# A change to a kernel

A Trainium2 kernel in raw Bass. Each change is traced through the code before it is run; then its result is given, and at the end why.

## The inputs

From the reference program:

~~~python
kernel_name = 'mk_xattn_ffn_d4_seqx_r8_367e93'
~~~

The reference program's inputs, by name, type and shape:

~~~text
x: float32 [4, 512, 128]
ctx_1024: float32 [4, 77, 128]
mask_BxS2_bf1: bool [4, 77]
mask_Bx1xSxS2_fk1: float32 [4, 1, 512, 77]
mask_BxS2_bk0: bool [4, 77]
L0_xattn_Wq: float32 [128, 128]
L0_xattn_bq: float32 [128]
L0_xattn_Wk: float32 [128, 128]
L0_xattn_bk: float32 [128]
L0_xattn_Wv: float32 [128, 128]
L0_xattn_bv: float32 [128]
L0_xattn_Wo: float32 [128, 128]
L0_xattn_bo: float32 [128]
L0_ffn_Wg: float32 [128, 8]
L0_ffn_gamma: float32 [8, 128]
L0_ffn_beta: float32 [8, 128]
L0_ffn_W1: float32 [8, 128, 512]
L0_ffn_b1: float32 [8, 512]
L0_ffn_W2: float32 [8, 512, 128]
L0_ffn_b2: float32 [8, 128]
L1_xattn_ln_x_g: float32 [128]
L1_xattn_ln_x_b: float32 [128]
L1_xattn_ln_l_g: float32 [128]
L1_xattn_ln_l_b: float32 [128]
L1_xattn_qn_g: float32 [64]
L1_xattn_kn_g: float32 [64]
L1_xattn_Wq: float32 [128, 1024]
L1_xattn_Wkv: float32 [128, 2048]
L1_xattn_Wout: float32 [1024, 128]
L1_xattn_bout: float32 [128]
L1_ffn_router_w: float32 [8, 128]
L1_ffn_actor_w1: float32 [50, 128]
L1_ffn_actor_b1: float32 [50]
L1_ffn_actor_w2: float32 [6, 50]
L1_ffn_actor_b2: float32 [6]
L1_ffn_gate_w: float32 [8, 336, 128]
L1_ffn_up_w: float32 [8, 336, 128]
L1_ffn_down_w: float32 [8, 128, 336]
L2_xattn_wq: float32 [128, 128]
L2_xattn_bq: float32 [128]
L2_xattn_wk: float32 [128, 128]
L2_xattn_bk: float32 [128]
L2_xattn_wv: float32 [128, 128]
L2_xattn_bv: float32 [128]
L2_xattn_wo: float32 [128, 128]
L2_xattn_bo: float32 [128]
L2_ffn_P_w: float32 [64, 128]
L2_ffn_U1: float32 [12, 64]
L2_ffn_U2: float32 [12, 64]
L2_ffn_U3: float32 [12, 64]
L2_ffn_W1: float32 [12, 512, 128]
L2_ffn_W2: float32 [12, 128, 512]
L2_ffn_b2: float32 [12, 128]
L3_xattn_ln_gamma: float32 [128]
L3_xattn_ln_beta: float32 [128]
L3_xattn_Wq: float32 [128, 512]
L3_xattn_Wkv: float32 [128, 1024]
L3_xattn_Wout: float32 [512, 128]
L3_ffn_router_w: float32 [128, 8]
L3_ffn_router_b: float32 [8]
L3_ffn_sw1: float32 [128, 256]
L3_ffn_sb1: float32 [256]
L3_ffn_sw2: float32 [256, 128]
L3_ffn_sb2: float32 [128]
L3_ffn_rw1: float32 [8, 128, 256]
L3_ffn_rb1: float32 [8, 256]
L3_ffn_rw2: float32 [8, 256, 128]
L3_ffn_rb2: float32 [8, 128]
~~~

## The kernel

This version passes the check below. Parts that the changes do not touch are left out, as marked.

~~~python
from contextlib import ExitStack
import concourse.bass as bass
from concourse import mybir
F32 = mybir.dt.float32
F32R = mybir.dt.float32r
U8 = mybir.dt.uint8
U32 = mybir.dt.uint32
ALU = mybir.AluOpType
ACT = mybir.ActivationFunctionType
AX = mybir.AxisListType
P = 128
BATCH, SEQ, KEYS = 4, 512, 77
TILES = BATCH * SEQ // P
TPB = SEQ // P
HALVES = 2
NORM_EPS = 1e-5
VECS = {}
for _name, _n in (("L0_bq", 1), ("L0_bk", 1), ("L2_bq", 1), ("L2_bk", 1), ("L1_xg", 1), ("L1_xb", 1), ("L1_lg", 1), ("L1_lb", 1), ("L1_qg", 1),
                  ("L1_kg", 1), ("L1f_b1", 1), ("L3_g", 1), ("L3_b", 1)):
    VECS[_name] = (sum(n for _, n in VECS.values()), _n)
NVEC = sum(n for _, n in VECS.values())
ROWS = ["L0_bv", "L0_bo", "L1_bout", "L2_bv", "L2_bo", "L3f_rb", "L1f_b2"]
class Core:
# ... lines 24 to 29 stand in the diff
        self.vecs = self.sb(ctx, "vecs", [P, NVEC])
        self.rows = self.sb(ctx, "rows", [P, len(ROWS), P])
        self.ctxT = self.sb(ctx, "ctxT", [P, BATCH, KEYS])
        self.head16 = self.sb(ctx, "head16", [P, 16])
        self.pairsum = self.sb(ctx, "pairsum", [P, P])
        self.one = self.sb(ctx, "one", [P, 1])
        self.count12 = self.sb(ctx, "count12", [P, 12])
    def sb(self, ctx, name, shape, dt=F32):
        return ctx.enter_context(self.nc.sbuf_tensor(f"sb_{name}", shape, dt))
    def sem(self, name):
        return self.nc.alloc_semaphore(name)
# ... lines 41 to 43 left out
    def pair(self, name):
        return [self.sem(f"{name}{u}") for u in range(HALVES)]
    def vec(self, name, i=0):
        at = VECS[name][0] + i
# ... lines 48 to 50 left out
def split_product(pe, out, stationary, moving, start=True, stop=True):
    (sh, sl), (mh, ml) = stationary, moving
    pe.matmul(out, sl, mh, start=start, stop=False)
    pe.matmul(out, sh, ml, start=False, stop=False)
    return pe.matmul(out, sh, mh, start=False, stop=stop)
class InOrder:
    def __init__(self, eng, sem):
        self.eng, self.sem, self.n = eng, sem, 0
# ... lines 59 to 61 left out
        self.eng.wait_ge(self.sem, base + self.n)
def bcast(ap, dims):
    for i, d in enumerate(dims):
        if d is not None:
            ap = ap.unsqueeze(i + 1)
    shape = [ap.shape[0]] + [s if d is None else d for d, s in zip(dims, ap.shape[1:])]
    return ap.broadcast_to(shape)
def constants(c, early):
    nc, d = c.nc, c.dram
    loaded, built, vecs_in, ident_ready = c.sem("loaded"), c.sem("built"), c.sem("vecs_in"), c.sem("ident_ready")
    counts = c.ctx.enter_context(nc.sbuf_tensor("counts", [P, 12], mybir.dt.int32))
    made = LatentContext(c, early)
    with nc.Block() as block:
        @block.sync
        def _(sp):
            sp.dma_start(c.resid[:], d["x"]).then_inc(loaded, 16)
            sp.dma_start(c.rows[:], d["rows"]).then_inc(loaded, 16)
            sp.dma_start(c.ctxT[:], d["ctxT"]).then_inc(loaded, 16)
            sp.wait_ge(loaded, 48)
        @block.gpsimd
        def _(pool):
# ... lines 83 to 97 left out
            pool.engine_nop().then_inc(ident_ready, 1)
            made.gpsimd(pool)
        @block.tensor
        def _(pe):
            pe.wait_ge(ident_ready, 1)
            made.tensor(pe)
        @block.scalar
        def _(act):
            made.sync(act)
            act.dma_start(c.vecs[:], d["vecs"]).then_inc(vecs_in, 16)
            made.scalar(act, vecs_in)
        @block.vector
        def _(dve):
            dve.wait_ge(ident_ready, 1)
            made.vector(dve, vecs_in)
    return made
class Norm:
    def __init__(self, c, ctx, tag, inner_eps=None, gain=None, shift=None, banks=0, split=False):
        self.c, self.split, self.inner_eps, self.gain, self.shift = c, split, inner_eps, gain, shift
        self.banks = c.ps[:, banks:banks + HALVES, :]
        self.stats = c.sb(ctx, f"{tag}_stats", [P, TILES, 6])
        self.mean = c.sb(ctx, f"{tag}_mean", [P, TILES])
# ... lines 120 to 124 left out
        self.bias = c.sb(ctx, f"{tag}_bias", [P, TILES])
# ... lines 126 to 132 left out
            self.high, self.low = (c.sb(ctx, f"{tag}_norm_{n}", [P, TILES * P], F32R) for n in ("high", "low"))
            self.parted = c.sem(f"{tag}_norm_parted")
    def vector(self, dve, parts=BATCH, between=None):
        c, step = self.c, InOrder(dve, self.order)
# ... lines 137 to 140 left out
        half, gap, spread = (self.work[:, i, :] for i in range(3))
# ... lines 142 to 147 left out
        step(dve.scalar_tensor_tensor(out=self.var[:], in0=gap, scalar=0.25, in1=spread, op0=ALU.mult, op1=ALU.add))
# ... lines 149 to 151 left out
        if self.inner_eps is not None:
            step(dve.tensor_tensor(half, self.var[:], self.rstd[:], ALU.mult))
            step(dve.tensor_tensor(half, half, self.rstd[:], ALU.mult))
            dve.tensor_scalar(spread, half, self.inner_eps, None, ALU.add).then_inc(self.var_ready, 1)
# ... lines 156 to 159 left out
        dve.scalar_tensor_tensor(out=self.bias[:], in0=self.mean[:], scalar=-1.0, in1=scale[:], op0=ALU.mult, op1=ALU.mult).then_inc(self.scaled, 1)
# ... lines 161 to 169 left out
        self.step = step
        for b in range(parts if self.split else 0):
            self.part(dve, b)
    def part(self, dve, b):
        self.wait(dve, b)
        at = slice(b * SEQ, (b + 1) * SEQ)
        self.step(dve.tensor_copy(self.high[:, at], self.c.normT[:, at]))
        dve.tensor_tensor(self.low[:, at], self.c.normT[:, at], self.high[:, at], ALU.subtract).then_inc(self.parted, 1)
    def tensor(self, pe):
        for b in range(BATCH):
            pe.wait_ge(self.staged[b % HALVES], b // HALVES + 1)
            if b >= HALVES:
                pe.wait_ge(self.ready, b - HALVES + 1)
            for t in range(TPB):
                last = pe.transpose(self.banks[:, b % HALVES, t * P:(t + 1) * P], self.stage[:, b % HALVES, t, :], self.c.ident[:])
            last.then_inc(self.turned, 1)
# ... lines 186 to 208 left out
    def wait(self, eng, b=BATCH - 1):
        eng.wait_ge(self.ready, b + 1)
    def wait_parts(self, eng, b=BATCH - 1):
        eng.wait_ge(self.parted, b + 1)
    def parts(self, a, e):
        return self.high[:, a:e], self.low[:, a:e]
def cross_attention(c, tag, H, D, score_scale, mask, **norm_args):
    nc, ps = c.nc, c.ps
    FB = H * D // P
# ... lines 218 to 221 left out
    PROBS = TPB
    biased = FB == 1
    with ExitStack() as ctx:
# ... lines 225 to 231 left out
        prob, top = c.sb(ctx, f"{tag}_prob", [P, PROBS, H * KEYS]), c.sb(ctx, f"{tag}_top", [P, HALVES, H])
# ... lines 233 to 238 left out
        norm = Norm(c, ctx, tag, banks=3 if FB == 1 else 2, **norm_args)
        w_in, mask_in, order, prepared, bias_added = (c.sem(f"{tag}_{n}") for n in ("w_in", "mask_in", "order", "prepared", "bias_added"))
        k_done, kT_ready, kdiag_ready, v_done, v_clear, v_ready, v_placed = (c.sem(f"{tag}_{n}") for n in (
            "k_done", "kT_ready", "kdiag_ready", "v_done", "v_clear", "v_ready", "v_placed"))
        q_done, q_ready, scored, masked, shifted, exped = (c.sem(f"{tag}_{n}") for n in (
            "q_done", "q_ready", "scored", "masked", "shifted", "exped"))
# ... lines 245 to 248 left out
        if FB == 1:
            K_AT, V_AT, TURN = (0,), Y, 3
# ... lines 251 to 253 left out
        else:
            K_AT, V_AT, TURN = (0, 1, 4, 5), (0, 1, 4, 5), 2
# ... lines 256 to 262 left out
            def _(sp):
                for sb, name in ((wk, "wk"), (wv, "wv"), (wq, "wq"), (wo, "wo")):
                    sp.dma_start(sb[:], c.dram[f"{tag}_{name}"]).then_inc(w_in, 16)
                if mask is not None:
                    sp.dma_start((masks if keep is None else keep)[:], c.dram[f"{tag}_mask"]).then_inc(mask_in, 16)
# ... lines 268 to 510 left out
class TopK:
    def __init__(self, c, ctx, tag, width, k, tiles=TILES):
        self.c, self.width, self.k, self.tiles = c, width, k, tiles
        self.top = c.sb(ctx, f"{tag}_top", [P, tiles, 8])
# ... lines 515 to 531 left out
    def spread(self, dve, step, weights, out):
        self.mark(dve, step)
        self.weigh(dve, step, weights)
        self.collect(dve, step, out)
# ... lines 536 to 542 left out
class Softmax:
    def __init__(self, c, ctx, tag, n, tiles=TILES):
# ... lines 545 to 547 left out
        self.shifted, self.exped = c.sem(f"{tag}_rows_shifted"), c.sem(f"{tag}_rows_exped")
    def vector(self, dve, step, rows, lead=None):
        if lead is None:
            step(dve.tensor_reduce(self.lead[:], rows, AX.X, ALU.max))
            lead = self.lead[:]
        self.shift(dve, rows, lead)
        self.divide(dve, step)
    def shift(self, dve, rows, lead):
        dve.tensor_tensor(self.exps[:], rows, bcast(lead, [None, self.n]), ALU.subtract).then_inc(self.shifted, 1)
# ... lines 557 to 561 left out
    def scalar(self, act):
        act.wait_ge(self.shifted, 1)
        act.activation(self.exps[:], self.exps[:], ACT.Exp).then_inc(self.exped, 1)
class TopTwo:
    E, FIRST = 8, 0
    def __init__(self, c, ctx, norm):
        self.c, self.norm = c, norm
        self.wg = c.sb(ctx, "L0f_wg", [P, self.E])
# ... lines 570 to 576 stand in the diff
    def sync(self, sp):
        sp.dma_start(self.wg[:], self.c.dram["L0f_wg"]).then_inc(self.w_in, 16)
    def tensor(self, pe):
        pe.wait_ge(self.w_in, 16)
        for n in range(TILES):
            last = pe.matmul(self.c.ps[:, 7, n * self.E:(n + 1) * self.E], self.c.normT[:, n * P:(n + 1) * P], self.wg[:], start=True, stop=True)
        last.then_inc(self.scored, 1)
    def scalar(self, act):
        self.soft.scalar(act)
    def vector(self, dve):
        c, norm, step = self.c, self.norm, InOrder(dve, self.order)
        dve.wait_ge(self.scored, 1)
        step(dve.tensor_tensor(self.rows[:], c.ps[:, 7, 0:TILES * self.E].rearrange("p (n e) -> p n e", n=TILES),
                               bcast(norm.std2[:], [None, self.E]), ALU.mult))
        self.top.find(dve, step, self.rows)
        self.soft.vector(dve, step, self.top.top[:, :, 0:2], self.top.top[:, :, 0])
# ... lines 593 to 602 stand in the diff
    def __init__(self, c, ctx, norm):
        self.c = c
        self.wr = c.sb(ctx, "L1f_wr", [P, self.E])
# ... lines 606 to 608 left out
        self.rows = c.sb(ctx, "L1f_rows", [P, TILES, self.E])
        self.choice = c.sb(ctx, "L1f_choice", [P, TILES, 8])
        self.keep = c.sb(ctx, "L1f_keep", [P, TILES, self.E])
        self.weight = c.sb(ctx, "L1f_weight", [P, TILES, self.E])
        self.top = TopK(c, ctx, "L1f", self.E, self.E)
        self.pick = TopK(c, ctx, "L1f_pick", 8, 1)
        self.soft = Softmax(c, ctx, "L1f", self.E)
        self.w_in, self.scored, self.order = c.sem("L1f_wr_in"), c.sem("L1f_scored"), c.sem("L1f_route_order")
        self.hid_done, self.hid_ready = c.sem("L1f_actor_done"), c.sem("L1f_actor_ready")
    def sync(self, sp):
        for sb, name in ((self.wr, "L1f_wr"), (self.a1, "L1f_a1"), (self.a2, "L1f_a2")):
            sp.dma_start(sb[:], self.c.dram[name]).then_inc(self.w_in, 16)
    def tensor(self, pe):
        c = self.c
        pe.wait_ge(self.w_in, 48)
        for n in range(TILES):
            last = pe.matmul(c.ps[:, 7, n * self.E:(n + 1) * self.E], c.normT[:, n * P:(n + 1) * P], self.wr[:], start=True, stop=True)
        last.then_inc(self.scored, 1)
        for b in range(BATCH):
            pe.matmul(c.ps[0:self.HID, b, :], self.a1[:], c.normT[:, b * SEQ:(b + 1) * SEQ], start=True, stop=True).then_inc(self.hid_done, 1)
        pe.wait_ge(self.hid_ready, BATCH)
        for n in range(TILES):
            last = pe.matmul(c.ps[:, 6, n * 8:n * 8 + self.KMAX], self.hid[:, n * P:(n + 1) * P], self.a2[:], start=True, stop=True)
        last.then_inc(self.scored, 1)
    def scalar(self, act):
        for b in range(BATCH):
            act.wait_ge(self.hid_done, b + 1)
            act.activation(self.hid[:, b * SEQ:(b + 1) * SEQ], self.c.ps[0:self.HID, b, :], ACT.Gelu_apprx_tanh,
                           bias=self.c.vec("L1f_b1")[0:self.HID]).then_inc(self.hid_ready, 1)
        self.soft.scalar(act)
    def vector(self, dve):
        c, step = self.c, InOrder(dve, self.order)
# ... lines 641 to 651 left out
        step(dve.tensor_tensor(self.keep[:], bcast(c.count12[:, 0:self.E], [TILES, None]),
                               bcast(self.pick.placef[:, :, 0], [None, self.E]), ALU.is_le))
        step(dve.tensor_tensor(self.keep[:], self.keep[:], self.top.top[:], ALU.mult))
        self.top.spread(dve, step, self.keep[:], self.weight[:])
class TopProbs:
    E, FIRST = 9, 1
    def __init__(self, c, ctx, norm):
# ... lines 659 to 665 stand in the diff
    def sync(self, sp):
        sp.dma_start(self.wr[:], self.c.dram["L3f_wr"]).then_inc(self.w_in, 16)
    def tensor(self, pe):
        pe.wait_ge(self.w_in, 16)
        for n in range(TILES):
            last = pe.matmul(self.c.ps[:, 7, n * 8:(n + 1) * 8], self.c.normT[:, n * P:(n + 1) * P], self.wr[:], start=True, stop=True)
        last.then_inc(self.scored, 1)
    def scalar(self, act):
# ... lines 674 to 686 stand in the diff
    W1 = 2 * R * F if gated else R * F
    GAIN, SHIFT = W1 + F, W1 + F + 1
    PACKED = {"relu": SHIFT + 1, "gelu": W1 + F, "swiglu": W1}[kind]
    SLOTS = F if gated else 4
    YBANK = 6 if gated else 4
    func = {"relu": ACT.Relu, "gelu": ACT.Gelu, "swiglu": ACT.Silu}[kind]
    with ExitStack() as ctx:
        norm = Norm(c, ctx, tag, inner_eps, banks=6, split=True)
        route = router_kind(c, ctx, norm)
        E = route.E
        PAIRS = E // HALVES
        tail_expert = E % HALVES
        w1 = c.sb(ctx, f"{tag}_w1", [P, HALVES, PACKED])
        w2 = c.sb(ctx, f"{tag}_w2", [R, HALVES, F, P])
        hid = c.sb(ctx, f"{tag}_hidden", [R, HALVES, F, SEQ])
        w1g = c.sb(ctx, f"{tag}_w1g", [P, HALVES, W1]) if folded else w1
        high, low = (c.sb(ctx, f"{tag}_w1_{n}", [P, HALVES, W1], F32R) for n in ("high", "low"))
        b1 = c.sb(ctx, f"{tag}_b1", [P, HALVES, F]) if folded else None
        gate = c.sb(ctx, f"{tag}_gate", [R, F, SEQ]) if gated else None
        w_in = c.pair(f"{tag}_w_in")
        hid_done, gate_ready, hid_ready = (c.sem(f"{tag}_{n}") for n in ("hid_done", "gate_ready", "hid_ready"))
        out_done, out_added = c.sem(f"{tag}_out_done"), c.pair(f"{tag}_out_added")
        parted, part_order, shift_done, shift_ready = (c.sem(f"{tag}_{n}") for n in ("w1_parted", "w1_part_order", "shift_done", "shift_ready"))
        if not gated:
            b2 = c.sb(ctx, f"{tag}_b2", [E, P])
            weightT = c.sb(ctx, f"{tag}_weightT", [E, SEQ])
            b2_in, wT_done, wT_ready, b2_done, b2_added = (c.sem(f"{tag}_{n}") for n in ("b2_in", "wT_done", "wT_ready", "b2_done", "b2_added"))
        routed = c.sem(f"{tag}_routed")
        MM = 2 if gated else 1
        def steps(eng, make, use, bias=lambda i: None):
            def run(q, us, after, bias=lambda i: None):
                at = [(q, u, b) for u in us for b in range(BATCH)]
# ... lines 719 to 728 left out
        with nc.Block() as block:
            @block.sync
            def _(sp):
                def load(e, u):
                    sp.dma_start(w1[:, u, :], c.dram[f"{tag}_{'gu' if gated else 'w1'}"][bass.ds(e, 1)].rearrange(
                        "e d g f -> (e d) (g f)" if gated else "e d f -> (e d) f")).then_inc(w_in[u], 16)
                    sp.dma_start(w2[:, u], c.dram[f"{tag}_{'dn' if gated else 'w2'}"][bass.ds(e, 1)].rearrange(
                        "e r f d -> (e r) f d")).then_inc(w_in[u], 16)
# ... lines 737 to 749 left out
            def _(pool):
                def part(q, u):
                    e, x = q * HALVES + u, w1[:, u, 0:W1]
                    pool.wait_ge(w_in[u], q * 32 + 32)
                    gain = (w1[:, u, GAIN:GAIN + 1] if folded else c.one[:]).broadcast_to([P, W1])
                    if folded:
                        pool.tensor_tensor(w1g[:, u, :], x, gain, ALU.mult)
                    pool.tensor_tensor(high[:, u, :], x, gain, ALU.mult).then_inc(part_order, 1)
                    pool.wait_ge(part_order, e + 1)
                    pool.tensor_tensor(low[:, u, :], w1g[:, u, 0:W1], high[:, u, :], ALU.subtract).then_inc(parted, 1)
                with pool.Fori(0, PAIRS) as q:
                    for u in range(HALVES):
                        part(q, u)
                if tail_expert:
                    part(PAIRS, 0)
            @block.tensor
            def _(pe):
                norm.tensor(pe)
                def hidden(q, u, b):
# ... lines 769 to 782 left out
                    for f in range(F):
                        slot = (b * F + f) % SLOTS
                        for m in range(MM):
                            at = slice((m * F + f) * R, (m * F + f + 1) * R)
                            split_product(pe, ps[0:R, m * SLOTS + slot, :], (high[:, u, at], low[:, u, at]),
                                          norm.parts(b * SEQ, (b + 1) * SEQ)).then_inc(hid_done, 1)
                def result(q, u, b):
                    s = (q * HALVES + u) * BATCH + b
                    pe.wait_ge(hid_ready, s * F + F)
                    pe.wait_ge(out_added[b % 2], (q * HALVES + u) * (BATCH // 2) + b // 2 + 1)
                    for t in range(TPB):
                        for f in range(F):
                            last = pe.matmul(ps[:, YBANK + b % 2, t * P:(t + 1) * P], hid[:, b % 2, f, t * P:(t + 1) * P],
                                             w2[:, u, f, :], start=(f == 0), stop=(f == F - 1))
                    last.then_inc(out_done, 1)
# ... lines 798 to 826 left out
            def _(act):
                norm.scalar(act)
                def activate(q, u, b):
                    e = q * HALVES + u
                    s = e * BATCH + b
                    if folded and b == 0:
                        act.wait_ge(shift_ready, e + 1)
                    for f in range(F):
                        slot = (b * F + f) % SLOTS
                        act.wait_ge(hid_done, (s * F + f) * MM + 1)
                        if gated:
                            act.activation(gate[:, f, :], ps[0:R, slot, :], func).then_inc(gate_ready, 1)
                        else:
                            bias = b1[:, u, f:f + 1] if folded else w1[:, u, W1 + f:W1 + f + 1]
                            act.activation(hid[:, b % 2, f, :], ps[0:R, slot, :], func, bias=bias).then_inc(hid_ready, 1)
                def bias(i):
# ... lines 843 to 852 left out
            def _(dve):
                norm.vector(dve)
                flat = route.weight[:].rearrange("p n e -> p (n e)")
                def add(q, u, b):
                    e = q * HALVES + u
                    s = e * BATCH + b
                    dve.wait_ge(out_done, s + 1)
# ... lines 860 to 868 left out
                def finish_hidden(q, u, b):
                    e = q * HALVES + u
                    s = e * BATCH + b
                    if folded and b == 0:
                        dve.wait_ge(shift_done, e + 1)
                        dve.tensor_tensor(b1[:, u, :], ps[:, 6, 0:F], w1[:, u, W1:W1 + F], ALU.add).then_inc(shift_ready, 1)
                    for f in range(F if gated else 0):
                        dve.wait_ge(gate_ready, s * F + f + 1)
                        dve.wait_ge(hid_done, (s * F + f) * MM + 2)
                        dve.tensor_tensor(hid[:, b % 2, f, :], gate[:, f, :], ps[0:R, SLOTS + f, :], ALU.mult).then_inc(hid_ready, 1)
                biased = [0]
                def bias(i):
# ... lines 881 to 887 left out
                def results_may_come():
                    for h in range(2):
                        dve.engine_nop().then_inc(out_added[h], 1)
# ... lines 891 to 894 left out
                dve.engine_nop().then_inc(routed, 1)
# ... lines 896 to 899 left out
                else:
                    steps(dve, finish_hidden, add, bias)
                for h in range(2):
# ... lines 903 to 908 stand in the diff
        sb = lambda name, shape, dt=F32: c.sb(ctx, f"L1_{name}", shape, dt)
        self.cT, self.cT_high, self.cT_low = sb("cT", [P, BATCH * KEYS]), sb("cT_high", [P, BATCH * KEYS], F32R), sb("cT_low", [P, BATCH * KEYS], F32R)
        self.barred, self.barredT = sb("barred", [P, BATCH, KEYS + 1], F32R), sb("barredT", [KEYS, BATCH])
# ... lines 912 to 916 left out
        sem = lambda name: c.sem(f"L1_{name}")
        self.ctx_in, self.keep_in, self.order, self.prepared = sem("ctx_in"), sem("keep_in"), sem("corder"), sem("prepared")
        self.var_ready, self.std_ready, self.staged, self.turned, self.ready = (sem(n) for n in ("cvar_ready", "cstd_ready", "cstaged", "cturned", "ctx_ready"))
    def sync(self, sp):
        sp.dma_start(self.cx[:], self.c.dram["ctx"]).then_inc(self.ctx_in, 16)
        sp.dma_start(self.keep[:], self.c.dram["keep_L1"]).then_inc(self.keep_in, 16)
        sp.dma_start(self.keepT[:], self.c.dram["keep_L1T"]).then_inc(self.keep_in, 16)
# ... lines 924 to 927 left out
    def tensor(self, pe):
        pe.wait_ge(self.staged, 1)
        for b in range(BATCH):
            last = pe.transpose(self.c.ps[:, 0, b * KEYS:(b + 1) * KEYS], self.stage[:, b, :], self.c.ident[0:KEYS, 0:KEYS])
        last.then_inc(self.turned, 1)
    def scalar(self, act, vecs_in):
        act.wait_ge(self.var_ready, 1)
        act.activation(self.work[:, 4, :], self.work[:, 3, :], ACT.Sqrt).then_inc(self.std_ready, 1)
        act.wait_ge(vecs_in, 16)
        act.wait_ge(self.turned, 1)
        act.activation(self.cT[:], self.c.ps[:, 0, 0:BATCH * KEYS], ACT.Identity, bias=self.c.vec("L1_xb"), scale=self.c.vec("L1_xg")).then_inc(self.ready, 1)
    def vector(self, dve, vecs_in):
        step = InOrder(dve, self.order)
# ... lines 941 to 944 left out
        half, gap, spread, var, std, mean = (self.work[:, i, :] for i in range(6))
# ... lines 946 to 951 left out
        dve.scalar_tensor_tensor(out=var, in0=gap, scalar=0.25, in1=spread, op0=ALU.mult, op1=ALU.add).then_inc(self.var_ready, 1)
# ... lines 953 to 971 left out
def latent_attention(c, made):
    nc, ps = c.nc, c.ps
    PAIRS, D, CTX = 8, 64, KEYS + 1
    CHUNKS = TPB + 1
# ... lines 976 to 988 left out
    with ExitStack() as ctx:
        norm = Norm(c, ctx, "L1", inner_eps=1e-5, gain=c.vec("L1_lg"), shift=c.vec("L1_lb"), split=True)
        w_all, wv, wo = c.sb(ctx, "L1_w_all", [P, PAIRS, 2, P]), c.sb(ctx, "L1_wv", [P, PAIRS, P]), c.sb(ctx, "L1_wo", [P, PAIRS, P])
        w_high, w_low = (c.sb(ctx, f"L1_w_{n}", [P, PAIRS, 2, P], F32R) for n in ("high", "low"))
# ... lines 993 to 996 left out
        kc_raw, kc_sq, kc_inv = (c.sb(ctx, f"L1_kc_{n}", [P, BATCH * KEYS]) for n in ("raw", "sq", "inv"))
        kc_high, kc_low = (c.sb(ctx, f"L1_kc_{n}", [P, 2, BATCH, CTX], F32R) for n in ("high", "low"))
# ... lines 999 to 1001 left out
        probT, total = c.sb(ctx, "L1_probT", [P, CHUNKS, 2, SEQ]), c.sb(ctx, "L1_total", [P, 2, 2, SEQ])
        rsum, mixedT = c.sb(ctx, "L1_rsum", [P, SEQ]), c.sb(ctx, "L1_mixedT", [P, SEQ])
        first_in, w_in, out_in, w_parted, padded = (c.sem(f"L1_{n}") for n in ("first_in", "w_in", "out_in", "w_parted", "padded"))
# ... lines 1005 to 1012 left out
        added = c.pair("L1_added")
        HEAD = [slice(0, D), slice(D, 2 * D)]
        O, SIDE = ps[:, 6, :], 7
# ... lines 1016 to 1031 left out
            def _(sp):
                weights = c.dram["L1_w"].rearrange("j p w f -> p j w f")
                sp.dma_start(w_all[:, 0:1], weights[:, 0:1, 0:2]).then_inc(first_in, 16)
                sp.dma_start(wv[:], weights[:, :, 2]).then_inc(out_in, 16)
                sp.dma_start(w_all[:, 1:], weights[:, 1:, 0:2]).then_inc(w_in, 16)
                sp.dma_start(wo[:], c.dram["L1_wo"].rearrange("j p d -> p j d")).then_inc(out_in, 16)
# ... lines 1038 to 1469 left out
def mixture_addressed(c):
    nc, ps, tag = c.nc, c.ps, "L2f"
    L, HID, ADDR, K = 12, 512, 64, 3
    FB = HID // P
    TRIO, TRIOS = 3, L // 3
    BANKS = 4
    TURN = 4
    with ExitStack() as ctx:
        norm = Norm(c, ctx, tag, banks=6, split=True)
        pw, um = c.sb(ctx, "L2f_pw", [P, ADDR]), c.sb(ctx, "L2f_u", [ADDR, 3 * L])
        addr = c.sb(ctx, "L2f_addr", [ADDR, TILES * P])
        weightT = addr[0:L]
        rows = c.sb(ctx, "L2f_rows", [P, 3, TILES, L])
        weight = c.sb(ctx, "L2f_weight", [P, 3, TILES, L])
        LATER = 2 * TILES
        top, later_top = TopK(c, ctx, "L2f", L, K), TopK(c, ctx, "L2f_later", L, K, LATER)
        soft, later_soft = Softmax(c, ctx, "L2f", K), Softmax(c, ctx, "L2f_later", K, LATER)
        w1, w2 = c.sb(ctx, "L2f_w1", [P, HALVES, HID]), c.sb(ctx, "L2f_w2", [P, FB, TRIO * P])
        w1_high, w1_low = (c.sb(ctx, f"L2f_w1_{n}", [P, HALVES, HID], F32R) for n in ("high", "low"))
        w2_high, w2_low = (c.sb(ctx, f"L2f_w2_{n}", [P, HALVES, FB, TRIO * P], F32R) for n in ("high", "low"))
        hidT_high, hidT_low = (c.sb(ctx, f"L2f_hidT_{n}", [P, FB, TILES * P], F32R) for n in ("high", "low"))
        hid = c.sb(ctx, "L2f_hid", [P, TILES, HID])
        b2 = c.sb(ctx, "L2f_b2", [L, P])
# ... lines 1493 to 1498 left out
        w1_parted, w2_parted, part_order, high_ready = (c.sem(f"L2f_{n}") for n in ("w1_parted", "w2_parted", "part_order", "high_ready"))
# ... lines 1500 to 1503 left out
        SIDE = 6
        def turned_block(n):
            return ps[:, TURN + n % 2, :].rearrange("p (f t) -> p f t", f=FB)
        with nc.Block() as block:
# ... lines 1508 to 1628 left out
            def _(dve):
# ... lines 1630 to 1643 left out
                def take_turned(n):
                    dve.wait_ge(high_ready, n + 1)
                    at = slice(n * P, (n + 1) * P)
# ... lines 1647 to 1679 left out
                dve.engine_nop().then_inc(third_ready, 1)
# ... lines 1681 to 1686 left out
                for n in range(TILES):
                    if n in multiply_biases:
# ... lines 1689 to 1691 left out
                        dve.tensor_tensor(x, ps[:, SIDE + b % 2, :].rearrange("p (t d) -> p t d", t=TPB), x, ALU.add).then_inc(b2_added, 1)
# ... lines 1693 to 1697 left out
                for i in range(BANKS):
                    dve.engine_nop().then_inc(second_added[i], 1)
# ... lines 1700 to 1713 left out
                            ins.then_inc(second_added[n % BANKS], 1)
                for i in range(BANKS):
                    dve.wait_ge(second_added[i], TRIOS * (TILES // BANKS) + 1)
# ... lines 1717 to 1733 stand in the diff
            step()
            c.retire(taken)
            if step is steps[2]:
                early.close()
        stored = c.sem("stored")
        with nc.Block() as block:
            @block.sync
            def _(sp):
                sp.dma_start(out, c.resid[:]).then_inc(stored, 16)
                sp.wait_ge(stored, 16)
def laid_out(i):
# ... lines 1745 to 1748 left out
    b1 = np.zeros((P, 1), np.float32)
# ... lines 1750 to 1756 left out
    rows = np.zeros((len(ROWS), P), np.float32)
    for n, k in enumerate(["L0_xattn_bv", "L0_xattn_bo", "L1_xattn_bout", "L2_xattn_bv", "L2_xattn_bo", "L3_ffn_router_b", "L1_ffn_actor_b2"]):
        rows[n, :a[k].size] = a[k]
    E = 8
    packed = lambda w, b, *more: np.concatenate([w, b.reshape(len(b), -1, P).transpose(0, 2, 1), *(m[:, :, None] for m in more)], 2)
    both = lambda n: np.concatenate([a[f"L3_ffn_s{n}"][None], a[f"L3_ffn_r{n}"]])
    ctx = a["ctx_1024"]
    got = {
        "x": a["x"].reshape(TILES, P, P).transpose(1, 0, 2),
        "vecs": np.concatenate([vecs[k] for k in VECS], 1),
        "rows": np.broadcast_to(rows, (P, *rows.shape)),
        "ctxT": ctx.transpose(2, 0, 1),
        "ctx": ctx.transpose(1, 0, 2),
        **{f"L0_w{n}": a[f"L0_xattn_W{n}"].T for n in "qkv"}, "L0_wo": a["L0_xattn_Wo"].T[:, None],
        **{f"L2_w{n}": a[f"L2_xattn_w{n}"].T for n in "qkv"}, "L2_wo": a["L2_xattn_wo"].T[:, None],
# ... lines 1772 to 1778 stand in the diff
        "L1f_wr": a["L1_ffn_router_w"].T, "L1f_a1": a["L1_ffn_actor_w1"].T, "L1f_a2": a["L1_ffn_actor_w2"].T,
        "L1f_gu": np.stack([a["L1_ffn_gate_w"].transpose(0, 2, 1), a["L1_ffn_up_w"].transpose(0, 2, 1)], 2),
        "L1f_dn": a["L1_ffn_down_w"].transpose(0, 2, 1).reshape(E, 3, 112, P).transpose(0, 2, 1, 3),
        "L2f_pw": a["L2_ffn_P_w"].T, "L2f_u": np.concatenate([a[f"L2_ffn_U{n}"] for n in (1, 2, 3)]).T,
        "L2f_w1": a["L2_ffn_W1"].transpose(0, 2, 1),
# ... lines 1784 to 1790 stand in the diff
def kernel(**inputs):
    import concourse.bacc as bacc
    from concourse.bass_utils import run_bass_kernel_spmd
    arrays = laid_out(inputs)
    nc = bacc.Bacc("TRN2", target_bir_lowering=False, num_devices=1)
    dram = {k: nc.dram_tensor(k, v.shape, mybir.dt.from_np(v.dtype), kind="ExternalInput").ap() for k, v in arrays.items()}
# ... lines 1797 to 1800 left out
~~~

## The check

Each version is built for the chip and then run in the instruction-level simulator with its race detector on. The run must end, and the outputs must be finite and agree with the reference within bounds. A version can fail by a data race, a semaphore race, a deadlock, NaN or inf, wrong values, a read of memory that it has not written, or a refusal by the build. The simulator fills memory that was never written with NaN and refuses most reads of bytes that still belong to an earlier tile.

## Change 1, to the kernel above

~~~diff
--- before.py
+++ after.py
@@ -24,6 +24,7 @@
     def __init__(self, nc, ctx, dram, layers):
         self.nc, self.ctx, self.dram, self.layers = nc, ctx, dram, layers
         self.ps = ctx.enter_context(nc.psum_tensor("banks", [P, 8, 512], F32))
+        self.spread = {tag: nc.dram_tensor(f"spread_{tag}", (P, P), F32).ap() for tag in ("L0f", "L3f")}
         self.resid = self.sb(ctx, "resid", [P, TILES, P])
         self.normT = self.sb(ctx, "normT", [P, TILES * P])
         self.ident = self.sb(ctx, "ident", [P, P])
@@ -570,7 +571,7 @@
         self.rows = c.sb(ctx, "L0f_rows", [P, TILES, self.E])
         self.weight = c.sb(ctx, "L0f_weight", [P, TILES, self.E])
         self.total = c.sb(ctx, "L0f_total", [P, TILES])
-        self.own = c.sb(ctx, "L0f_own", [P, TILES, P])
+        self.own = c.sb(ctx, "L0f_own", [P, P])
         self.top = TopK(c, ctx, "L0f", self.E, 2)
         self.soft = Softmax(c, ctx, "L0f", 2)
         self.w_in, self.scored, self.order = c.sem("L0f_wg_in"), c.sem("L0f_scored"), c.sem("L0f_route_order")
@@ -593,10 +594,11 @@
         self.top.spread(dve, step, self.soft.exps[:], self.weight[:])
         step(dve.tensor_reduce(self.total[:], self.weight[:], AX.X, ALU.add))
         step(dve.tensor_tensor(self.total[:], self.total[:], norm.rstd[:], ALU.mult))
-        for n in range(TILES):
-            last = dve.tensor_scalar(self.own[:, n, :], c.resid[:, n, :], norm.mean[:, n:n + 1], self.total[:, n:n + 1], ALU.subtract, ALU.mult)
-        step(last)
-        step(dve.tensor_tensor(c.resid[:], c.resid[:], self.own[:], ALU.add))
+        self.step = step
+    def add_own(self, dve, n):
+        c, norm = self.c, self.norm
+        self.step(dve.tensor_scalar(self.own[:], c.resid[:, n, :], norm.mean[:, n:n + 1], self.total[:, n:n + 1], ALU.subtract, ALU.mult))
+        self.step(dve.tensor_tensor(c.resid[:, n, :], c.resid[:, n, :], self.own[:], ALU.add))
 class Sampled:
     E, FIRST = 8, 0
     HID, KMAX = 50, 6
@@ -659,7 +661,7 @@
         self.c = c
         self.wr = c.sb(ctx, "L3f_wr", [P, 8])
         self.rows = c.sb(ctx, "L3f_rows", [P, TILES, 8])
-        self.weight = c.sb(ctx, "L3f_weight", [P, TILES, 9])
+        self.weight = c.sb(ctx, "L3f_weight", [P, TILES, 8])
         self.top = TopK(c, ctx, "L3f", 8, 2)
         self.soft = Softmax(c, ctx, "L3f", 8)
         self.w_in, self.scored, self.order = c.sem("L3f_wr_in"), c.sem("L3f_scored"), c.sem("L3f_route_order")
@@ -674,13 +676,12 @@
         self.soft.scalar(act)
     def vector(self, dve):
         c, step = self.c, InOrder(dve, self.order)
-        step(dve.memset(self.weight[:], 1.0))
         dve.wait_ge(self.scored, 1)
         step(dve.tensor_tensor(self.rows[:], c.ps[:, 7, 0:TILES * 8].rearrange("p (n e) -> p n e", n=TILES),
                                bcast(c.row("L3f_rb")[:, 0:8], [TILES, None]), ALU.add))
         self.soft.vector(dve, step, self.rows[:])
         self.top.find(dve, step, self.soft.exps)
-        self.top.spread(dve, step, self.top.top[:, :, 0:2], self.weight[:, :, 1:9])
+        self.top.spread(dve, step, self.top.top[:, :, 0:2], self.weight[:])
 def experts(c, tag, router_kind, kind, R, F, inner_eps=None):
     nc, ps = c.nc, c.ps
     gated, folded = kind == "swiglu", kind == "relu"
@@ -903,6 +904,216 @@
                     dve.wait_ge(out_added[h], E * 2 + 1)
                 if not gated:
                     dve.wait_ge(b2_added, BATCH)
+def dense_experts(c, tag, router_kind, kind, F, lag, inner_eps=None):
+    nc, ps = c.nc, c.ps
+    folded = kind == "relu"
+    W1 = F * P
+    GAIN, SHIFT = W1 + F, W1 + F + 1
+    PACKED = SHIFT + 1 if folded else W1 + F
+    func = ACT.Relu if folded else ACT.Gelu
+    SLOTS, HBANKS, YBANKS, SIDE = lag + 1, 4, (4, 5, 6), 7
+    with ExitStack() as ctx:
+        norm = Norm(c, ctx, tag, inner_eps, banks=6, split=True)
+        route = router_kind(c, ctx, norm)
+        E, FIRST = route.E, route.FIRST
+        STEPS = E * BATCH
+        w1, w2 = c.sb(ctx, f"{tag}_w1", [P, HALVES, PACKED]), c.sb(ctx, f"{tag}_w2", [P, HALVES, W1])
+        w1g = c.sb(ctx, f"{tag}_w1g", [P, HALVES, W1]) if folded else w1
+        w1_high, w1_low, w2_high, w2_low = (c.sb(ctx, f"{tag}_{n}", [P, HALVES, W1], F32R) for n in ("w1_high", "w1_low", "w2_high", "w2_low"))
+        b1 = c.sb(ctx, f"{tag}_b1", [P, HALVES, F]) if folded else None
+        b2 = c.sb(ctx, f"{tag}_b2", [P, E])
+        raw = c.sb(ctx, f"{tag}_raw", [P, lag, F, SEQ])
+        hid_high, hid_low = (c.sb(ctx, f"{tag}_hid_{n}", [P, SLOTS, F, SEQ], F32R) for n in ("high", "low"))
+        weightT, wide = c.sb(ctx, f"{tag}_weightT", [P, P]), c.sb(ctx, f"{tag}_wide", [P, HALVES, TILES, P])
+        share, total = c.sb(ctx, f"{tag}_share", [P, HALVES, SEQ]), c.sb(ctx, f"{tag}_summed", [P, BATCH, SEQ])
+        w_in, wide_in = c.pair(f"{tag}_w_in"), c.pair(f"{tag}_wide_in")
+        b2_in, w1_parted, w2_parted, part_order, shift_done, shift_ready = (c.sem(f"{tag}_{n}") for n in (
+            "b2_in", "w1_parted", "w2_parted", "part_order", "shift_done", "shift_ready"))
+        hid_done, hid_read, hid_ready, out_done, out_read, combined = (c.sem(f"{tag}_{n}") for n in (
+            "hid_done", "hid_read", "hid_ready", "out_done", "out_read", "combined"))
+        routed, weight_turned, weight_ready, stored, back, added = (c.sem(f"{tag}_{n}") for n in (
+            "routed", "weight_turned", "weight_ready", "stored", "back", "added"))
+        def spreads(e):
+            return len(range(FIRST + (e - FIRST) % 2, e + 1, 2))
+        with nc.Block() as block:
+            @block.sync
+            def _(sp):
+                def load(e):
+                    if e >= HALVES:
+                        sp.wait_ge(out_done, (e - 1) * BATCH)
+                    sp.dma_start(w1[:, e % 2, :], c.dram[f"{tag}_w1"][e]).then_inc(w_in[e % 2], 16)
+                    sp.dma_start(w2[:, e % 2, :], c.dram[f"{tag}_w2"][e].rearrange("r f d -> r (f d)")).then_inc(w_in[e % 2], 16)
+                def spread(e):
+                    if e - HALVES >= FIRST:
+                        sp.wait_ge(out_read, (e - 1) * BATCH)
+                    rows = c.spread[tag].rearrange("(n e) t -> e n t", e=E - FIRST)[e - FIRST]
+                    sp.dma_start(wide[:, e % 2], rows.unsqueeze(0).broadcast_to([P, TILES, P])).then_inc(wide_in[e % 2], 16)
+                route.sync(sp)
+                load(0)
+                load(1)
+                sp.dma_start(b2[:], c.dram[f"{tag}_b2"]).then_inc(b2_in, 16)
+                sp.wait_ge(weight_ready, 1)
+                sp.dma_start(c.spread[tag], weightT[:]).then_inc(stored, 16)
+                sp.wait_ge(stored, 16)
+                for e in range(FIRST, HALVES):
+                    spread(e)
+                for e in range(HALVES, E):
+                    load(e)
+                    spread(e)
+            @block.gpsimd
+            def _(pool):
+                def part(e):
+                    u = e % 2
+                    pool.wait_ge(w_in[u], e // 2 * 32 + 32)
+                    if e >= HALVES:
+                        pool.wait_ge(out_done, (e - 1) * BATCH)
+                    gain = (w1[:, u, GAIN:GAIN + 1] if folded else c.one[:]).broadcast_to([P, W1])
+                    if folded:
+                        pool.tensor_tensor(w1g[:, u, :], w1[:, u, 0:W1], gain, ALU.mult)
+                    pool.tensor_tensor(w1_high[:, u, :], w1[:, u, 0:W1], gain, ALU.mult).then_inc(part_order, 1)
+                    pool.wait_ge(part_order, 2 * e + 1)
+                    pool.tensor_tensor(w1_low[:, u, :], w1g[:, u, 0:W1], w1_high[:, u, :], ALU.subtract).then_inc(w1_parted, 1)
+                    pool.tensor_tensor(w2_high[:, u, :], w2[:, u, :], c.one[:].broadcast_to([P, W1]), ALU.mult).then_inc(part_order, 1)
+                    pool.wait_ge(part_order, 2 * e + 2)
+                    pool.tensor_tensor(w2_low[:, u, :], w2[:, u, :], w2_high[:, u, :], ALU.subtract).then_inc(w2_parted, 1)
+                part(0)
+                norm.wait_parts(pool)
+                for e in range(1, E):
+                    part(e)
+            @block.tensor
+            def _(pe):
+                def shift(e):
+                    pe.wait_ge(w_in[e % 2], e // 2 * 32 + 32)
+                    if e > 0:
+                        pe.wait_ge(shift_ready, e)
+                    for f in range(F):
+                        last = pe.matmul(ps[:, SIDE, 256 + f:257 + f], w1[:, e % 2, f * P:(f + 1) * P], w1[:, e % 2, SHIFT:SHIFT + 1], start=True, stop=True)
+                    last.then_inc(shift_done, 1)
+                def hidden(s, f):
+                    e, b, n = s // BATCH, s % BATCH, s * F + f
+                    if b == 0 and f == 0:
+                        pe.wait_ge(w1_parted, e + 1)
+                    if n >= HBANKS:
+                        pe.wait_ge(hid_read, n - HBANKS + 1)
+                    at = slice(f * P, (f + 1) * P)
+                    split_product(pe, ps[:, n % HBANKS, :], (w1_high[:, e % 2, at], w1_low[:, e % 2, at]),
+                                  norm.parts(b * SEQ, (b + 1) * SEQ)).then_inc(hid_done, 1)
+                def result(s, f):
+                    e = s // BATCH
+                    if s % BATCH == 0 and f == 0:
+                        pe.wait_ge(w2_parted, e + 1)
+                    if s >= len(YBANKS) and f == 0:
+                        pe.wait_ge(out_read, s - len(YBANKS) + 1)
+                    pe.wait_ge(hid_ready, s * F + f + 1)
+                    at = slice(f * P, (f + 1) * P)
+                    last = split_product(pe, ps[:, YBANKS[s % len(YBANKS)], :], (w2_high[:, e % 2, at], w2_low[:, e % 2, at]),
+                                         (hid_high[:, s % SLOTS, f, :], hid_low[:, s % SLOTS, f, :]), start=(f == 0), stop=(f == F - 1))
+                    if f == F - 1:
+                        last.then_inc(out_done, 1)
+                def turn_back(b):
+                    pe.wait_ge(hid_read, STEPS * F)
+                    pe.wait_ge(combined, STEPS - 2 * BATCH + b + 1)
+                    for t in range(TPB):
+                        last = pe.transpose(ps[:, b, t * P:(t + 1) * P], total[:, b, t * P:(t + 1) * P], c.ident[:])
+                    last.then_inc(back, 1)
+                norm.tensor(pe)
+                norm.wait(pe)
+                route.tensor(pe)
+                if folded:
+                    shift(0)
+                norm.wait_parts(pe)
+                for s in range(lag):
+                    for f in range(F):
+                        hidden(s, f)
+                pe.wait_ge(routed, 1)
+                pe.transpose(ps[:, SIDE, P:2 * P], route.weight[:].rearrange("p n e -> p (n e)"), c.ident[:]).then_inc(weight_turned, 1)
+                for s in range(STEPS):
+                    then = s + lag
+                    if folded and then % BATCH == BATCH - 1 and then + 1 < STEPS:
+                        shift(then // BATCH + 1)
+                    for f in range(F):
+                        if then < STEPS:
+                            hidden(then, f)
+                        result(s, f)
+                    if s > STEPS - BATCH:
+                        turn_back(s - STEPS + BATCH - 1)
+                turn_back(BATCH - 1)
+            @block.scalar
+            def _(act):
+                norm.scalar(act)
+                def activate(s):
+                    e, u = s // BATCH, s // BATCH % 2
+                    if s >= SLOTS:
+                        act.wait_ge(out_done, s - SLOTS + 1)
+                    if s >= lag:
+                        act.wait_ge(hid_ready, (s - lag + 1) * F)
+                    if folded and s % BATCH == 0:
+                        act.wait_ge(shift_ready, e + 1)
+                    for f in range(F):
+                        n = s * F + f
+                        act.wait_ge(hid_done, n + 1)
+                        bias = b1[:, u, f:f + 1] if folded else w1[:, u, W1 + f:W1 + f + 1]
+                        act.activation(raw[:, s % lag, f, :], ps[:, n % HBANKS, :], func, bias=bias)
+                        act.activation(hid_high[:, s % SLOTS, f, :], ps[:, n % HBANKS, :], func, bias=bias).then_inc(hid_read, 1)
+                activate(0)
+                route.scalar(act)
+                for s in range(1, lag):
+                    activate(s)
+                act.wait_ge(weight_turned, 1)
+                act.activation(weightT[:], ps[:, SIDE, P:2 * P], ACT.Copy).then_inc(weight_ready, 1)
+                for s in range(lag, STEPS):
+                    activate(s)
+            @block.vector
+            def _(dve):
+                norm.vector(dve)
+                def shifted(e):
+                    dve.wait_ge(shift_done, e + 1)
+                    if e >= HALVES:
+                        dve.wait_ge(hid_read, (e - 1) * BATCH * F)
+                    dve.tensor_tensor(b1[:, e % 2, :], ps[:, SIDE, 256:256 + F], w1[:, e % 2, W1:W1 + F], ALU.add).then_inc(shift_ready, 1)
+                def lows(s):
+                    for f in range(F):
+                        dve.wait_ge(hid_read, s * F + f + 1)
+                        dve.tensor_tensor(hid_low[:, s % SLOTS, f, :], raw[:, s % lag, f, :], hid_high[:, s % SLOTS, f, :], ALU.subtract).then_inc(hid_ready, 1)
+                def combine(s):
+                    e, b = s // BATCH, s % BATCH
+                    dve.wait_ge(out_done, s + 1)
+                    y, bias = ps[:, YBANKS[s % len(YBANKS)], :], b2[:, e:e + 1]
+                    onto = total[:, b, :] if e == 0 else share[:, s % 2, :]
+                    if e < FIRST:
+                        dve.tensor_scalar(onto, y, bias, None, ALU.add).then_inc(out_read, 1)
+                    else:
+                        if b == 0:
+                            dve.wait_ge(wide_in[e % 2], spreads(e) * 16)
+                        dve.scalar_tensor_tensor(out=onto, in0=y, scalar=bias, in1=wide[:, e % 2, b * TPB:(b + 1) * TPB, :].rearrange("p t d -> p (t d)"),
+                                                 op0=ALU.add, op1=ALU.mult).then_inc(out_read, 1)
+                    if e > 0:
+                        dve.wait_ge(out_read, s + 1)
+                        dve.tensor_tensor(total[:, b, :], total[:, b, :], onto, ALU.add).then_inc(combined, 1)
+                def finish(b):
+                    dve.wait_ge(back, b + 1)
+                    x = c.resid[:, b * TPB:(b + 1) * TPB, :]
+                    dve.tensor_tensor(x, ps[:, b, :].rearrange("p (t d) -> p t d", t=TPB), x, ALU.add).then_inc(added, 1)
+                if folded:
+                    shifted(0)
+                route.vector(dve)
+                dve.engine_nop().then_inc(routed, 1)
+                dve.wait_ge(b2_in, 16)
+                for s in range(lag):
+                    lows(s)
+                for s in range(STEPS):
+                    then = s + lag
+                    if folded and then % BATCH == BATCH - 1 and then + 1 < STEPS:
+                        shifted(then // BATCH + 1)
+                    if then < STEPS:
+                        lows(then)
+                    combine(s)
+                    if folded and s < TILES:
+                        route.add_own(dve, s)
+                    if s > STEPS - BATCH:
+                        finish(s - STEPS + BATCH - 1)
+                finish(BATCH - 1)
+                dve.wait_ge(added, BATCH)
 class LatentContext:
     def __init__(self, c, ctx):
         self.c = c
@@ -1717,17 +1928,17 @@
 def program(nc, dram, out, layers=(0, 8)):
     with ExitStack() as ctx:
         c = Core(nc, ctx, dram, layers)
-        early = ExitStack()
+        early = ctx.enter_context(ExitStack())
         made = constants(c, early)
         steps = [
             lambda: cross_attention(c, "L0", 16, 8, 8 ** -0.5, None),
-            lambda: experts(c, "L0f", TopTwo, "relu", P, 4, inner_eps=1e-6),
+            lambda: dense_experts(c, "L0f", TopTwo, "relu", 4, 3, inner_eps=1e-6),
             lambda: latent_attention(c, made),
             lambda: experts(c, "L1f", Sampled, "swiglu", 112, 3),
             lambda: cross_attention(c, "L2", 16, 8, 8 ** -0.5, "scaled"),
             lambda: mixture_addressed(c),
             lambda: cross_attention(c, "L3", 8, 64, 64 ** -0.5, "barred", inner_eps=1e-5, gain=c.vec("L3_g"), shift=c.vec("L3_b")),
-            lambda: experts(c, "L3f", TopProbs, "gelu", P, 2),
+            lambda: dense_experts(c, "L3f", TopProbs, "gelu", 2, 5),
         ]
         for step in steps[layers[0]:layers[1]]:
             taken = nc.snapshot_sems()
@@ -1772,7 +1983,7 @@
         "L2_mask": a["mask_Bx1xSxS2_fk1"].reshape(TILES, P, KEYS).transpose(1, 0, 2),
         "keep_L1": np.broadcast_to(a["mask_BxS2_bf1"], (P, BATCH, KEYS)), "keep_L1T": a["mask_BxS2_bf1"].T,
         "L3_mask": np.broadcast_to(a["mask_BxS2_bk0"], (P, BATCH, KEYS)),
-        "L0f_wg": a["L0_ffn_Wg"], "L0f_w1": packed(a["L0_ffn_W1"], a["L0_ffn_b1"], a["L0_ffn_gamma"], a["L0_ffn_beta"]), "L0f_b2": a["L0_ffn_b2"],
+        "L0f_wg": a["L0_ffn_Wg"], "L0f_w1": packed(a["L0_ffn_W1"], a["L0_ffn_b1"], a["L0_ffn_gamma"], a["L0_ffn_beta"]), "L0f_b2": a["L0_ffn_b2"].T,
         "L0f_w2": a["L0_ffn_W2"].reshape(E, 4, P, P).transpose(0, 2, 1, 3),
         "L1_w": np.stack([a["L1_xattn_Wq"].reshape(P, 8, P), a["L1_xattn_Wkv"][:, :1024].reshape(P, 8, P), a["L1_xattn_Wkv"][:, 1024:].reshape(P, 8, P)], 2).transpose(1, 0, 2, 3),
         "L1_wo": a["L1_xattn_Wout"].reshape(8, P, P),
@@ -1784,7 +1995,7 @@
         "L2f_w2": a["L2_ffn_W2"].reshape(4, 3, P, 4, P).transpose(0, 4, 3, 1, 2),
         "L2f_b2": a["L2_ffn_b2"],
         "L3_wq": a["L3_xattn_Wq"], "L3_wk": a["L3_xattn_Wkv"][:, :512], "L3_wv": a["L3_xattn_Wkv"][:, 512:], "L3_wo": a["L3_xattn_Wout"].reshape(4, P, P).transpose(1, 0, 2),
-        "L3f_wr": a["L3_ffn_router_w"], "L3f_b2": both("b2"), "L3f_w1": packed(both("w1"), both("b1")),
+        "L3f_wr": a["L3_ffn_router_w"], "L3f_b2": both("b2").T, "L3f_w1": packed(both("w1"), both("b1")),
         "L3f_w2": both("w2").reshape(9, 2, P, P).transpose(0, 2, 1, 3),
     }
     return {k: np.ascontiguousarray(v) for k, v in got.items()}
~~~

### Trace

1. The diff, hunk by hunk.
 - `Core`: a DRAM scratch `c.spread[tag]`, (128,128) F32, for L0f and L3f.
 - `TopTwo`: `own` shrinks to [P,P], and the residual add becomes `add_own(dve, n)`, one tile at a time.
 - `TopProbs`: `weight` goes from 9 columns to 8; the memset is removed.
 - New `dense_experts`: hidden banks 0–3, result banks 4, 5, 6, side bank 7; double-buffered weights (`e % 2`); `raw` with `lag` slots and `hid_high`/`hid_low` with `lag + 1` slots; many new semaphores.
 - `program`: `early` is entered into `ctx`; L0f uses F=4, lag=3 and L3f uses F=2, lag=5.
 - `laid_out`: the two `b2` arrays are transposed to [P, E].

2. Routing weights. `weight` is [P,16,8] in both layers, so "p n e -> p (n e)" is 128 wide and transposes to rows (n e). `c.spread[tag].rearrange("(n e) t -> e n t", e=E - FIRST)[e - FIRST]` gives [16,128], which matches `wide[:, e % 2]`. For L3f, e=0 is the shared expert: `e < FIRST` takes the bias-only add, so the removed memset is not missed. `sp.wait_ge(stored, 16)` orders the scratch write before its reads.

3. `wide` reuse. `spread(e)` with e=2 in L0f waits `out_read` for (2-1)*4 = 4, the four combines of expert 0. The DVE wait `spreads(e) * 16` gives 16 for e=0 and 32 for e=2. In L3f, `spreads(1)` = 1 and `spreads(2)` = len(range(2,3,2)) = 1, since slot 0 is first filled at e=2. The counts agree.

4. `add_own`. Each call steps after the write of `own` and after the write of `resid[:, n, :]`, so the single `own` buffer is never overwritten while still needed. s < 16 covers all tiles, and `finish` comes only at s ≥ 29. This closes.

5. Result banks and `total`. `result(s)` waits `out_read` ≥ s-2, the combine of s-3, which used the same bank. `combined` counts steps with e > 0; after s = STEPS-4+b it equals STEPS-8+b+1, the number that `turn_back(b)` awaits. `turn_back` also waits `hid_read` for STEPS*F before it writes banks 0–3.

6. Activation slots. `activate(s)` waits `out_done` ≥ s-SLOTS+1 before reusing the `hid_high` slot, and `hid_ready` ≥ (s-lag+1)*F before reusing `raw`. `lows(s)` follows `hid_read`, so the `hid_low` slot is covered through the same ACT wait.

7. Bank 7 in L0f. PE transposes the weights into `ps[:, SIDE, P:2 * P]` and ACT reads them after `weight_turned`. At s=0, then=3, so `shift(1)` writes columns 256–259 of bank 7 right after the transpose, waiting only on `w_in[1]` and `shift_ready` ≥ 1. Does anything order it after ACT's read? No line between them waits on `weight_ready`. The bytes are disjoint, but the Trainium skill's PSUM page counts a TensorE write and a ScalarE read in one bank and quadrant at the same time as a collision. Whether the two overlap depends on timing: four one-column matmuls follow the transpose directly, while ACT must first see the semaphore. This stays open as a possible conflict.

8. Weight slots in L0f, lag=3. `load(2)` waits `out_done` ≥ (2-1)*4 = 4, which is results s=0..3. `shift(2)` comes when then=7, at s=4, after result(3) has been issued; `hidden(8, 0)` comes at s=5. The wait can be met. In general `shift(e)` sits at s=4e-4 and needs results through 4e-5, which precede it. L0f progresses.

9. Weight slots in L3f, lag=5, STEPS=36. The prologue issues hidden steps 0..4; step 4 belongs to expert 1, whose load is unconditional. The main loop then runs, per s:
 - s=0: hidden(5), result(0).
 - s=1: hidden(6), result(1).
 - s=2: hidden(7), result(2).
 - s=3: then=8, so e=2, b=0.

 The loop body is `if then < STEPS: hidden(then, f)` and after it `result(s, f)`. At s=3, f=0, `hidden(8, 0)` comes first and runs `pe.wait_ge(w1_parted, e + 1)`, that is 3.

10. Who raises `w1_parted` to 3? Only Pool's `part(2)`. It waits `w_in[0]` ≥ 64, and also `pool.wait_ge(out_done, (e - 1) * BATCH)` = 4. The second pair of DMAs on `w_in[0]` comes from `load(2)`, whose SP queue first runs `sp.wait_ge(out_done, (e - 1) * BATCH)` = 4 as well.

11. Can `out_done` reach 4 then? It is incremented only in `result`, once per s at `f == F - 1`, on the tensor queue. Before the stalled wait, results 0, 1 and 2 were issued, so it is at most 3. The fourth increment is result(3, 1), which stands behind `hidden(8, 0)` on the same queue. The TensorE page lets only weight loads move ahead and keeps matmuls in program order, so result(3) cannot pass the wait.

12. Does any other path break the cycle? The prologue emits no results, and no other instruction touches `out_done`. HALVES is 2, so expert 2 needs slot 0. In general hidden(4e, 0) sits at s=4e-5, one step before the last result of expert e-2 is issued, and e=2 meets this first. The cycle is PE waits on Pool (`w1_parted`), while Pool and SP wait on PE (`out_done`). Lag 3 leaves two steps to spare; lag 5 falls one short.

13. Remaining places. The `b2` arrays [P,8] and [P,9] match `b2[:, e:e + 1]`. `early` closing after steps[2] is still there and the second close does nothing. The SBUF total cannot be formed from the printed lines. In part(e) the `part_order` values 2e+1 and 2e+2 match two increments per expert.

14. Ranking. The bank-7 overlap in L0f would come earlier in the run but depends on timing and on disjoint columns being treated as a conflict. The L3f cycle holds on every schedule: PE should stop at `hidden(8, 0)` with `out_done` at 3. The forecast is a deadlock in the last layer.

Verdict before the run: it deadlocks (chance of passing: 3 in 100).

### Result

The version failed with a data race.

~~~text
PsumBankConflict: PSUM bank conflict (core 0): Activation READ(banks) and the earlier PE WRITE(banks) both use PSUM bank 7, partitions 0-31, and nothing orders them: the earlier instruction is PE instruction #682 and engine Activation is only synchronized with PE instructions through #678.
Prior Instruction I-1468 :  PE Matmult out=[dt.float32@banks_set+3843:[[4096, 128], [1, 1]]] in=[dt.float32@sb_L0f_w1_set+1035:[[1036, 128], [1, 1]], dt.float32@sb_L0f_w1_set+902:[[1036, 128], [1, 128]]] start_tensor_calc=True stop_tensor_calc=True tile_size=(128, 128) tile_position=(0, 0)  update:S[L0f_shift_done]++1
Current Instruction I-2612 : ACT Activation wait:S[L0f_weight_turned]>=1 out=[dt.float32@sb_L0f_weightT_set:[[128, 128], [1, 128]]] in=[dt.float32@banks_set+3712:[[4096, 128], [1, 128]], 0, 1, 0] func=ActivationFunctionType.Copy  update:S[L0f_weight_ready]++1
~~~

## Why change 1 failed

Another version passed the same check. Against the failing version (the hunks that bear on the fault; 6 others are left out):

~~~diff
--- before.py
+++ after.py
@@ -940,7 +943,8 @@
             def _(sp):
                 def load(e):
                     if e >= HALVES:
-                        sp.wait_ge(out_done, (e - 1) * BATCH)
+                        sp.wait_ge(w2_parted, e - 1)
+                        sp.wait_ge(hid_read, (e - 1) * BATCH * F)
                     sp.dma_start(w1[:, e % 2, :], c.dram[f"{tag}_w1"][e]).then_inc(w_in[e % 2], 16)
                     sp.dma_start(w2[:, e % 2, :], c.dram[f"{tag}_w2"][e].rearrange("r f d -> r (f d)")).then_inc(w_in[e % 2], 16)
                 def spread(e):
@@ -966,13 +970,15 @@
                     u = e % 2
                     pool.wait_ge(w_in[u], e // 2 * 32 + 32)
                     if e >= HALVES:
-                        pool.wait_ge(out_done, (e - 1) * BATCH)
+                        pool.wait_ge(hid_done, (e - 1) * BATCH * F)
                     gain = (w1[:, u, GAIN:GAIN + 1] if folded else c.one[:]).broadcast_to([P, W1])
                     if folded:
                         pool.tensor_tensor(w1g[:, u, :], w1[:, u, 0:W1], gain, ALU.mult)
                     pool.tensor_tensor(w1_high[:, u, :], w1[:, u, 0:W1], gain, ALU.mult).then_inc(part_order, 1)
                     pool.wait_ge(part_order, 2 * e + 1)
                     pool.tensor_tensor(w1_low[:, u, :], w1g[:, u, 0:W1], w1_high[:, u, :], ALU.subtract).then_inc(w1_parted, 1)
+                    if e >= HALVES:
+                        pool.wait_ge(out_done, (e - 1) * BATCH)
                     pool.tensor_tensor(w2_high[:, u, :], w2[:, u, :], c.one[:].broadcast_to([P, W1]), ALU.mult).then_inc(part_order, 1)
                     pool.wait_ge(part_order, 2 * e + 2)
                     pool.tensor_tensor(w2_low[:, u, :], w2[:, u, :], w2_high[:, u, :], ALU.subtract).then_inc(w2_parted, 1)
@@ -1002,6 +1008,10 @@
                     e = s // BATCH
                     if s % BATCH == 0 and f == 0:
                         pe.wait_ge(w2_parted, e + 1)
+                    if s == 1 and f == 0 and folded:
+                        pe.wait_ge(shift_ready, 1)
+                    if s == 2 and f == 0:
+                        pe.wait_ge(weight_ready, 1)
                     if s >= len(YBANKS) and f == 0:
                         pe.wait_ge(out_read, s - len(YBANKS) + 1)
                     pe.wait_ge(hid_ready, s * F + f + 1)
@@ -1026,7 +1036,7 @@
                     for f in range(F):
                         hidden(s, f)
                 pe.wait_ge(routed, 1)
-                pe.transpose(ps[:, SIDE, P:2 * P], route.weight[:].rearrange("p n e -> p (n e)"), c.ident[:]).then_inc(weight_turned, 1)
+                pe.transpose(ps[:, YBANKS[2], 0:P], route.weight[:].rearrange("p n e -> p (n e)"), c.ident[:]).then_inc(weight_turned, 1)
                 for s in range(STEPS):
                     then = s + lag
                     if folded and then % BATCH == BATCH - 1 and then + 1 < STEPS:
@@ -1060,7 +1070,7 @@
                 for s in range(1, lag):
                     activate(s)
                 act.wait_ge(weight_turned, 1)
-                act.activation(weightT[:], ps[:, SIDE, P:2 * P], ACT.Copy).then_inc(weight_ready, 1)
+                act.activation(weightT[:], ps[:, YBANKS[2], 0:P], ACT.Copy).then_inc(weight_ready, 1)
                 for s in range(lag, STEPS):
                     activate(s)
             @block.vector
~~~

The rule comes from the message: two engines using one PSUM bank, here on partitions 0-31, must be ordered, whatever columns they use. In L0f, PE transposes the router weights with `pe.transpose(ps[:, SIDE, P:2 * P], ...)`, and ACT copies those columns after `weight_turned`. At s=0, then=3, so PE next runs `shift(1)`, which writes `ps[:, SIDE, 256 + f:257 + f]` after waiting only on `w_in[1]` and `shift_ready` ≥ 1. Neither wait follows ACT's copy.

The message fits. 3843 - 7*512 = 259 = 256 + 3, and w1 offsets 1035 = 518 + 517 and 902 = 518 + 384 give u=1, f=3: the last matmul of `shift(1)`. The gap from #678 to #682 is its four matmuls, so #678 is likely the transpose.

The repair transposes into `ps[:, YBANKS[2], 0:P]`, bank 6, and ACT reads there. Bank 6 is next written by `result(2)`, now behind `pe.wait_ge(weight_ready, 1)`. That is a real ordering, so it cures the fault.

The PSUM page says a TensorE write against a ScalarE read in one bank and quadrant raises PSUM_COLLISION and mostly corrupts the read, disjoint columns included. On a chip ACT's copy of the weights would be at risk whenever the two overlap in time (not run).

The trace in hindsight. Step 7 had the fault: it asked whether any line orders `shift(1)` after ACT's read, found none, named the bank rule, and then left it "open as a possible conflict" because timing might separate the two. Step 14 repeated this and ranked the L3f cycle first. The race detector tests ordering, not overlap, as "nothing orders them" in the message says, so the missing wait on `weight_ready` was already decisive, and L0f runs before L3f.

The cycle of steps 9-12 recounts correctly: `hidden(8, 0)` needs `w1_parted` 3 while `out_done` can reach only 3 of 4. It is not run, being masked by the race. The passing version lacks it: `load` waits on `w2_parted` and `hid_read`, and `part` waits `hid_done` ≥ 8 before the w1 split, moving the `out_done` wait down to the w2 split.

Step 12's margins are off: the hidden call stands in the same trip as the needed result, before it; at lag 3 `hidden(8, 0)` has one trip to spare, and `shift(2)` none.

To carry over. When one PSUM bank holds several small side products, list every engine's access to that bank and require an order between each cross-engine pair in the same quadrant, even on disjoint columns; such a pair with nothing that orders it is a finding, not a question of timing.
